# A change to a kernel

A Trainium2 kernel in Tile for eight cores. Each change is traced through the code before it is run; then its result is given, and at the end why.

## The inputs

From the reference program:

~~~python
kernel_name = 'mk_seq_postln_d1_jaxref_r4_91b065'
~~~

The reference program's inputs, by name, type and shape, before any split over the cores:

~~~text
L0_attn_hidden_states: bfloat16 [8, 1024, 256]
L0_attn_Wq: bfloat16 [256, 256]
L0_attn_bq: bfloat16 [256]
L0_attn_Wk: bfloat16 [256, 256]
L0_attn_bk: bfloat16 [256]
L0_attn_Wv: bfloat16 [256, 256]
L0_attn_bv: bfloat16 [256]
L0_attn_Wo: bfloat16 [256, 256]
L0_attn_bo: bfloat16 [256]
L0_ffn_ln1_g: bfloat16 [256]
L0_ffn_ln1_b: bfloat16 [256]
L0_ffn_w1: bfloat16 [1024, 256]
L0_ffn_b1: bfloat16 [1024]
L0_ffn_ln2_g: bfloat16 [1024]
L0_ffn_ln2_b: bfloat16 [1024]
L0_ffn_w2: bfloat16 [256, 1024]
L0_ffn_b2: bfloat16 [256]
~~~

## The kernel

This version passes the check below.

~~~python
from contextlib import ExitStack
import concourse.bass as bass
from concourse import mybir
from concourse.libnrt import (
    PhysicalAddress,
    get_dma_mask_from_physical,
    logical_to_physical_core_id,
)
ACT = mybir.ActivationFunctionType
ALU = mybir.AluOpType
AX = mybir.AxisListType
ENG = mybir.EngineType
BF16 = mybir.dt.bfloat16
F32 = mybir.dt.float32
EPS = 1e-5
CORES = ("core_a", "core_b", "hbm")
def input_shard_spec():
    return {
        "L0_attn_hidden_states": (CORES, None, None),
        "L0_ffn_w1": (CORES, None),
        "L0_ffn_w2": (None, CORES),
        "L0_ffn_ln2_g": (CORES,),
        "L0_ffn_ln2_b": (CORES,),
    }
def kernel(tc, ins, outs):
    nc = tc.nc
    out = outs[0]
    x = ins["L0_attn_hidden_states"]
    PE, DVE, SC, GP = nc.tensor, nc.vector, nc.scalar, nc.gpsimd
    with ExitStack() as ctx:
        cst = ctx.enter_context(tc.tile_pool(name="cst", bufs=1))
        ps_mm = ctx.enter_context(tc.tile_pool(name="psmm", bufs=8, space=bass.MemoryType.PSUM))
        def T(shape, dt, name):
            return cst.tile(shape, dt, name=name)
        def mm():
            return ps_mm.tile([128, 512], F32, name="mmps", tag="mm")
        def tpt():
            return ps_mm.tile([128, 2, 512], BF16, name="tpps", tag="mm")
        po_t = mm
        CHUNKS = [(t, 1) for t in range(8)]
        NCH = len(CHUNKS)
        recv = [T([128, 8, n * 256], BF16, "recv%d" % k) for k, (_, n) in enumerate(CHUNKS)]
        sc_all = T([128, 8, 2], F32, "sc_all")
        t1_all = T([128, 8, 2, 128], BF16, "t1_all")
        t2c = T([128, 8, 258], BF16, "t2c")
        DVE.memset(t2c[:, :, 256:257], 1.0 / 1024.0)
        DVE.memset(t2c[:, :, 257:258], -1.0 / 1024.0)
        p4_all = T([128, 8, 4], F32, "p4_all")
        shared = [sc_all[:], t1_all[:], t2c[:], p4_all[:]] + [r[:] for r in recv]
        ctx.enter_context(tc.manual_schedule())
        cc = ctx.enter_context(
            tc.collective(replica_groups=[list(range(8))], shared_outs=shared, sems=4 + NCH))
        sem_sc, sem_t1, sem_t2, sem_p4 = cc.sems[0:4]
        sem_o = cc.sems[4:]
        def peer(arm, r):
            base = arm.logical - arm.logical % 8
            phys = logical_to_physical_core_id(base + r, arm.node_id_4)
            return PhysicalAddress.from_phys(phys, node_id=arm.node_id_4), phys
        def push(arm, dst, src, sem, r):
            pa, phys = peer(arm, r)
            mask = get_dma_mask_from_physical(arm.pa.phys, phys)
            cc.remote_dma(dst, src, remote_sem=sem, pid=pa.pnc, routing_id=pa.rid, dma_engine_mask=mask)
            return bin(mask).count("1")
        def push_all(arm, dst, src, sem):
            near, far = [], []
            cross = 0
            for d in range(8):
                pa, phys = peer(arm, d)
                mask = get_dma_mask_from_physical(arm.pa.phys, phys)
                one = bass.Dst(dst, rid=pa.rid, pnc=pa.pnc, write_sem=sem.sem)
                if mask == 0xFFFF:
                    near.append(one)
                else:
                    far.append(one)
                    cross |= mask
            assert len(near) == 4 and len(far) == 4 and bin(cross).count("1") == 8
            cc.remote_dma_fused([
                bass.RemoteDMATransfer(dma_engine_mask=0xFFFF & ~cross, src=bass.Src(src), dsts=near),
                bass.RemoteDMATransfer(dma_engine_mask=cross, src=bass.Src(src), dsts=far),
            ])
        x_sb = T([128, 8, 256], BF16, "x_sb")
        xv = x[0, :, :].rearrange("(p t) d -> p t d", t=8)
        wn = {nm: T([128, 2, 256], BF16, nm + "_n") for nm in ("Wk", "Wv", "Wq", "Wo")}
        wsh = T([128, 512], BF16, "wsh")
        def wload(eng, nm):
            eng.dma_start(wn[nm][:], ins["L0_attn_" + nm][:, :].rearrange("(c p) d -> p c d", p=128))
        warm = T([128, 128], BF16, "warm")
        DVE.memset(warm[:], 0.0)
        bpad = T([128, 256], BF16, "bpad")
        DVE.memset(bpad[:], 0.0)
        off = {}
        vrowa = T([128, 128], BF16, "vrowa")
        DVE.memset(vrowa[:], 0.0)
        vrowb = T([128, 128], BF16, "vrowb")
        DVE.memset(vrowb[:], 0.0)
        bvrow = T([128, 256], BF16, "bvrow")
        DVE.memset(bvrow[:], 0.0)
        def rows(dst, eng, lst):
            r0 = 0
            for nm, n in lst:
                eng.dma_start(dst[r0:r0 + n, :], ins[nm][:].rearrange("(c p) -> c p", p=128))
                off[nm] = r0
                r0 += n
        wload(nc.scalar, "Wk")
        nc.sync.dma_start(x_sb[:, 0:2, :], xv[:, 0:2, :])
        nc.sync.dma_start(bpad[0:1, :], ins["L0_attn_bk"][:].unsqueeze(0))
        nc.scalar.dma_start(wsh[:, 256:512].rearrange("p (c h) -> p c h", c=2),
                            ins["L0_ffn_w2"][:, :].rearrange("(c p) h -> p c h", p=128))
        nc.sync.dma_start(wsh[:, 0:256], ins["L0_ffn_w1"][:, :])
        nc.sync.dma_start(x_sb[:, 2:4, :], xv[:, 2:4, :])
        nc.sync.dma_start(x_sb[:, 4:6, :], xv[:, 4:6, :])
        nc.sync.dma_start(x_sb[:, 6:8, :], xv[:, 6:8, :])
        rows(vrowa, nc.sync, [("L0_attn_bq", 2)])
        bo_b = T([128, 256], BF16, "bo_b")
        nc.sync.dma_start(bo_b[:], ins["L0_attn_bo"][:].partition_broadcast(128))
        wload(nc.sync, "Wq")
        nc.sync.dma_start(bvrow[0:1, :], ins["L0_attn_bv"][:].unsqueeze(0))
        wload(nc.sync, "Wv")
        wload(nc.sync, "Wo")
        rows(vrowb, nc.sync, [("L0_ffn_ln2_g", 1), ("L0_ffn_ln2_b", 1), ("L0_ffn_b2", 2), ("L0_ffn_ln1_g", 2),
                              ("L0_ffn_ln1_b", 2), ("L0_ffn_b1", 8)])
        SC.preload_act_table_set("natural_log_exp_and_others")
        ones = T([128, 128], BF16, "ones")
        DVE.memset(ones[:], 1.0)
        ones_f = T([128, 128], F32, "ones_f")
        DVE.memset(ones_f[:], 1.0)
        eps6 = T([128, 1], F32, "eps6")
        DVE.memset(eps6[:], 1e-6)
        inv1024 = T([128, 1], BF16, "inv1024")
        DVE.memset(inv1024[:], 1.0 / 1024.0)
        ident = T([128, 128], BF16, "ident")
        GP.memset(ident[:], 0.0)
        GP.affine_select(out=ident[:], in_=ident[:], compare_op=ALU.not_equal, fill=1.0, base=0,
                         pattern=[[-1, 128]], channel_multiplier=1)
        hm8 = T([128, 8], BF16, "hm8")
        GP.memset(hm8[:], 1.0)
        GP.affine_select(out=hm8[:], in_=hm8[:], compare_op=ALU.is_ge, fill=0.0, base=0,
                         pattern=[[-16, 8]], channel_multiplier=1)
        GP.affine_select(out=hm8[:], in_=hm8[:], compare_op=ALU.is_ge, fill=0.0, base=15,
                         pattern=[[16, 8]], channel_multiplier=-1)
        dsel = T([128, 1152], BF16, "dsel")
        DVE.memset(dsel[:], 0.0)
        wkT = T([128, 2, 256], BF16, "wkT")
        wvT = T([128, 2, 256], BF16, "wvT")
        wqT = T([128, 2, 256], BF16, "wqT")
        woT = T([128, 2, 256], BF16, "woT")
        xT = T([128, 2, 1024], BF16, "xT")
        k_sb = T([128, 8, 256], BF16, "k_sb")
        q_sb = T([128, 2, 1024], BF16, "q_sb")
        tps = {}
        def wt_pe(nm):
            tps[nm] = tpt()
            for dc in range(2):
                for c in range(2):
                    PE.transpose(tps[nm][:, dc, c * 128:(c + 1) * 128], wn[nm][:, c, dc * 128:(dc + 1) * 128], ident[:])
        def wo_pe():
            tps["Wo"] = mm()
            for dc in range(2):
                for c in range(2):
                    PE.matmul(tps["Wo"][:, dc * 256:(dc + 1) * 256], wn["Wo"][:, c, dc * 128:(dc + 1) * 128],
                              cmat[:, c, :], start=(c == 0), stop=(c == 1))
        def wo_cp(eng):
            copy(eng, woT[:].rearrange("p g d -> p (g d)"), tps["Wo"][:])
        mps = {}
        mbo = T([128, 1], F32, "mbo")
        mean = T([128, 8], F32, "mean")
        nm16 = T([128, 8], F32, "nm16")
        nmean = T([128, 8], F32, "nmean")
        vs = T([128, 8], F32, "vs")
        inv256 = T([128, 1], BF16, "inv256")
        DVE.memset(inv256[:], 1.0 / 256.0)
        bojunk = T([128, 256], BF16, "bojunk")
        VSC = (1.0 + EPS) ** 0.5 / 16.0
        def bo_mean():
            SC.activation(bojunk[:], bo_b[:], ACT.Copy, scale=1.0 / 256.0, accum_out=mbo[:])
        def x_mean(pr):
            if not mps:
                mps[0] = mm()
            for t in (2 * pr, 2 * pr + 1):
                for dc in range(2):
                    PE.matmul(mps[0][:, t:t + 1], xT[:, dc, t * 128:(t + 1) * 128], inv256[:],
                              start=(dc == 0), stop=(dc == 1))
        def mean_cp():
            DVE.tensor_scalar(mean[:], mps[0][:, 0:8], mbo[:], None, ALU.add)
        def mean_neg():
            GP.tensor_scalar(nm16[:], mean[:], -VSC, None, ALU.mult)
            GP.tensor_scalar(nmean[:], mean[:], -1.0, None, ALU.mult)
        def wt_cp(nm, dst, ev):
            copy(ev, dst[:], tps[nm][:, :, 0:256])
        def xt_pe(pr):
            tps[pr] = tpt()
            for tt in range(2):
                for dc in range(2):
                    PE.transpose(tps[pr][:, dc, tt * 128:(tt + 1) * 128],
                                 x_sb[:, pr * 2 + tt, dc * 128:(dc + 1) * 128], ident[:])
        def xt_cp(pr, ev):
            copy(ev, xT[:, :, pr * 256:(pr + 1) * 256], tps[pr][:, :, 0:256])
        kps, fr, fe = {}, {}, {}
        seen = {}
        def acc(key, total):
            seen[key] = seen.get(key, 0) + 1
            return dict(start=seen[key] == 1, stop=seen[key] == total, skip_group_check=True)
        def kt(pr):
            if pr not in kps:
                kps[pr] = mm()
            return kps[pr]
        def k_bias(pr):
            for tt in range(2):
                PE.matmul(kt(pr)[:, tt * 256:(tt + 1) * 256], ones[:], bpad[:], **acc(("k", pr), 6))
        def k_half(pr, tt):
            t = pr * 2 + tt
            sl = slice(t * 128, (t + 1) * 128)
            o = kt(pr)[:, tt * 256:(tt + 1) * 256]
            for dc in range(2):
                PE.matmul(o, xT[:, dc, sl], wkT[:, dc, :], **acc(("k", pr), 6))
        def f_exp(key):
            fe[key] = T([128, 512], BF16, "fe%s" % str(key).replace(", ", "_").strip("()"))
            SC.activation(fe[key][:], fr[key][0][:], ACT.Exp, scale=fr[key][1])
        def k_relu(pr, eng=SC):
            r = T([128, 512], F32, "frk%d" % pr)
            if eng is SC:
                SC.activation(r[:], kps[pr][:], ACT.Relu, scale=-1.0)
            else:
                DVE.tensor_scalar(r[:], kps[pr][:], 0.0, None, ALU.min)
            fr[pr] = (r, -1.0 if eng is SC else 1.0)
        def k_max(pr):
            DVE.scalar_tensor_tensor(out=k_sb[:, pr * 2:pr * 2 + 2, :].rearrange("p t d -> p (t d)"), in0=kps[pr][:],
                                     scalar=1.0, in1=fe[pr][:], op0=ALU.add, op1=ALU.max)
        hps = mm()
        ksps = mm()
        def h_acc(t):
            for g in range(2):
                PE.matmul(ksps[:, g:g + 1], k_sb[:, t, g * 128:(g + 1) * 128], ones[:, 0:1],
                          **acc("ks", 16))
            for c in range(2):
                PE.matmul(hps[:, c * 256:(c + 1) * 256], x_sb[:, t, c * 128:(c + 1) * 128], k_sb[:, t, :],
                          **acc("h", 16))
        qps = {}
        def q_proj(n, g):
            pq = mm()
            qps[n, g] = pq
            ns = slice(n * 512, (n + 1) * 512)
            gs = slice(g * 128, (g + 1) * 128)
            for dc in range(2):
                PE.matmul(pq[:], wqT[:, dc, gs], xT[:, dc, ns], start=(dc == 0), stop=(dc == 1))
        def q_relu(n, g, eng=SC):
            r = T([128, 512], F32, "frq%d%d" % (n, g))
            p = qps[n, g]
            if eng is SC:
                SC.activation(r[:], p[:], ACT.Relu, scale=-1.0, bias=nbq[:, g:g + 1])
            else:
                DVE.tensor_scalar(r[:], p[:], bq[:, g:g + 1], 0.0, ALU.add, ALU.min)
            fr[n, g] = (r, -1.0 if eng is SC else 1.0)
        def q_max(n, g):
            DVE.scalar_tensor_tensor(out=q_sb[:, g, n * 512:(n + 1) * 512], in0=qps[n, g][:], scalar=bq1[:, g:g + 1],
                                     in1=fe[n, g][:], op0=ALU.add, op1=ALU.max)
        absum = T([128, 2], F32, "absum")
        junk = T([128, 256], BF16, "junk")
        sc_send = T([128, 2], F32, "sc_send")
        cmat = T([128, 2, 256], BF16, "cmat")
        hm = T([128, 8, 16], BF16, "hm")
        hmf = hm[:].rearrange("p a b -> p (a b)")
        emat = T([128, 4, 16, 16], BF16, "emat")
        emv = emat[:].rearrange("p c (g b) i -> p c g (b i)", g=2)
        nhalf = T([128, 8], F32, "nhalf")
        cola = T([128, 4], F32, "cola")
        colb = T([128, 16], F32, "colb")
        nbq = T([128, 2], F32, "nbq")
        bq1 = T([128, 2], F32, "bq1")
        bq = cola[:, 0:2]
        ksb = T([128, 2], BF16, "ksb")
        krow = T([128, 256], BF16, "krow")
        DVE.memset(krow[:], 0.0)
        xb = T([128, 8, 256], BF16, "xb")
        lnb = T([128, 1], BF16, "lnb")
        def col(nm, i=0, n=1):
            return colb[:, off[nm] + i:off[nm] + i + n]
        h_sb = T([128, 2, 256], BF16, "h_sb")
        kvm = T([128, 2, 128], BF16, "kvm")
        m_sb = T([128, 2, 256], BF16, "m_sb")
        qn = T([128, 2, 1024], BF16, "qn")
        s2 = T([128, 2], F32, "s2")
        delta = T([128, 2], F32, "delta")
        thr = T([128, 2], F32, "thr")
        nthr = T([128, 2], F32, "nthr")
        gd = T([128, 1], F32, "gd")
        thi = T([128, 512], BF16, "thi")
        tlo = T([128, 512], BF16, "tlo")
        tq = T([128, 512], BF16, "tq")
        t1s = T([128, 2, 128], BF16, "t1s")
        t2s = T([128, 256], BF16, "t2s")
        t2raw = T([128, 256], BF16, "t2raw")
        p4s = T([128, 4], F32, "p4s")
        hn = T([128, 8, 256], BF16, "hn")
        xc = T([128, 8, 256], F32, "xc")
        hT = T([128, 2, 1024], BF16, "hT")
        rin = T([128, 2, 8], F32, "rin")
        rr = T([128, 2, 8], F32, "rr")
        rho = T([128, 8], F32, "rho")
        s4 = T([128, 4], F32, "s4")
        ccol = T([128, 4], BF16, "ccol")
        crow = T([128, 256], F32, "crow")
        t2f = T([128, 256], BF16, "t2f")
        py = {}
        sc4 = T([128, 4, 2], F32, "sc4")
        sc2 = T([128, 2, 2], F32, "sc2")
        def scales(k):
            if k == 0:
                GP.tensor_tensor(out=sc4[:], in0=sc_all[:, 0:4, :], in1=sc_all[:, 4:8, :], op=ALU.add)
                GP.tensor_tensor(out=sc2[:], in0=sc4[:, 0:2, :], in1=sc4[:, 2:4, :], op=ALU.add)
                GP.tensor_tensor(out=s2[:], in0=sc2[:, 0, :], in1=sc2[:, 1, :], op=ALU.add)
                GP.tensor_scalar(thr[:], s2[:], 0.5 / 262144.0, 0.5e-5, ALU.mult, ALU.max)
            elif k == 1:
                GP.tensor_scalar(nthr[:], s2[:], -0.5 / 262144.0, -0.5e-5, ALU.mult, ALU.min)
            else:
                GP.tensor_scalar(delta[:], s2[:], 1.0 / 262144.0, 1e-5, ALU.mult, ALU.max)
        def quant(i, step, eng=GP):
            sl = slice(i * 256, (i + 1) * 256)
            w = wsh[:, sl]
            if step == 0:
                eng.tensor_scalar(thi[:, sl], w, thr[:, i:i + 1], None, ALU.is_gt)
            elif step == 1:
                eng.tensor_scalar(tlo[:, sl], w, nthr[:, i:i + 1], None, ALU.is_lt)
            else:
                eng.tensor_tensor(out=tq[:, sl], in0=thi[:, sl], in1=tlo[:, sl], op=ALU.subtract)
        dns, lns, zs, zbs = {}, {}, {}, {}
        def den(n):
            dns[n] = mm()
            k = 0
            for g in range(2):
                for c in range(4):
                    o = c * 256 + g * 128
                    PE.matmul(dns[n][:, 0:128], dsel[:, o:o + 128], q_sb[:, g, (n * 4 + c) * 128:(n * 4 + c + 1) * 128],
                              start=(k == 0), stop=(k == 7))
                    k += 1
        def z_ln(n):
            lns[n] = T([128, 128], F32, "lnz%d" % n)
            SC.activation(lns[n][:], dns[n][:, 0:128], ACT.Ln, bias=eps6[:])
        def z_exp(n):
            zs[n] = T([128, 128], BF16, "zz%d" % n)
            SC.activation(zs[n][:], lns[n][:], ACT.Exp, scale=-1.0)
        def z_add(n):
            lns[n] = T([128, 128], F32, "zr%d" % n)
            DVE.tensor_scalar(lns[n][:], dns[n][:, 0:128], 1e-6, None, ALU.add)
        def z_rec(n):
            DVE.reciprocal(out=lns[n][:], in_=lns[n][:])
        def z_cp(n, eng=None):
            zs[n] = T([128, 128], BF16, "zc%d" % n)
            (eng or DVE).tensor_copy(zs[n][:], lns[n][:])
        def zb(n, pr):
            zbs[n, pr] = mm()
            for g in range(2):
                for cc_ in range(2):
                    o = g * 256 + cc_ * 128
                    PE.matmul(zbs[n, pr][:, o:o + 128], emv[:, pr * 2 + cc_, g, :], zs[n][:], start=True, stop=True)
        def qn_mul(n, pr):
            ns = slice(n * 512 + pr * 256, n * 512 + (pr + 1) * 256)
            DVE.tensor_tensor(out=qn[:, :, ns], in0=q_sb[:, :, ns],
                              in1=zbs[n, pr][:].rearrange("p (g t) -> p g t", g=2), op=ALU.mult)
        def x_bo(t, eng=GP):
            eng.tensor_tensor(out=xb[:, t, :], in0=x_sb[:, t, :], in1=bo_b[:], op=ALU.add)
        def y_pre(pr):
            if pr not in py:
                py[pr] = mm()
            PE.matmul(py[pr][:], ident[:], xb[:, pr * 2:pr * 2 + 2, :].rearrange("p t d -> p (t d)"),
                      **acc(("y", pr), 5))
        def y_mm(t):
            if t // 2 not in py:
                py[t // 2] = mm()
            o = py[t // 2][:, (t % 2) * 256:(t % 2 + 1) * 256]
            for g in range(2):
                PE.matmul(o, qn[:, g, t * 128:(t + 1) * 128], m_sb[:, g, :], **acc(("y", t // 2), 5))
        def yt(t):
            return py[t // 2][:, (t % 2) * 256:(t % 2) * 256 + 256]
        yjunk = [T([128, 256], BF16, "yjunk%d" % t) for t in range(8)]
        def y_var(t):
            SC.activation(yjunk[t][:], yt(t), ACT.Square, scale=VSC, bias=nm16[:, t:t + 1], accum_out=vs[:, t:t + 1])
        nmr = T([128, 8], F32, "nmr")
        hts = {}
        def ht_pe(p, dc, n=2):
            hts[p, dc] = tpt()
            for i in range(n):
                PE.transpose(hts[p, dc][:, 0, i * 128:(i + 1) * 128], hn[:, p * 2 + i, dc * 128:(dc + 1) * 128], ident[:])
        def ht_cp(p, dc, eng, n=2):
            o = hT[:, dc, p * 256:p * 256 + n * 128]
            if eng is SC:
                SC.activation(o, hts[p, dc][:, 0, 0:n * 128], ACT.Identity,
                              scale=col("L0_ffn_ln1_g", dc), bias=col("L0_ffn_ln1_b", dc))
            else:
                DVE.tensor_scalar(o, hts[p, dc][:, 0, 0:n * 128], col("L0_ffn_ln1_g", dc), col("L0_ffn_ln1_b", dc),
                                  ALU.mult, ALU.add)
        def y_nmr(a, b, eng=GP):
            eng.tensor_tensor(out=nmr[:, a:b], in0=nmean[:, a:b], in1=rr[:, 1, a:b], op=ALU.mult)
        def y_norm(t, eng=None):
            if eng is SC:
                SC.activation(hn[:, t, :], yt(t), ACT.Identity, scale=rr[:, 1, t:t + 1], bias=nmr[:, t:t + 1])
            else:
                DVE.tensor_scalar(hn[:, t, :], yt(t), mean[:, t:t + 1], rr[:, 1, t:t + 1], ALU.subtract, ALU.mult)
        def r_pow(a, b):
            GP.tensor_tensor(out=rr[:, 1, a:b], in0=rin[:, 1, a:b], in1=nhalf[:, 0:b - a], op=ALU.pow)
        def rin1(a, b, eng=DVE):
            eng.tensor_scalar(rin[:, 1, a:b], vs[:, a:b], EPS * EPS, None, ALU.add)
        def rin0(a, b, eng=DVE):
            eng.tensor_scalar(rin[:, 0, a:b], vs[:, a:b], 1.0 / (1.0 + EPS), EPS, ALU.mult, ALU.add)
        def rho0(a, b):
            GP.tensor_tensor(out=rr[:, 0, a:b], in0=rin[:, 0, a:b], in1=nhalf[:, 0:b - a], op=ALU.pow)
        def rho1(a, b):
            GP.tensor_tensor(out=rho[:, a:b], in0=rin[:, 1, a:b], in1=rr[:, 1, a:b], op=ALU.mult)
        def rho2(a, b):
            GP.tensor_tensor(out=rho[:, a:b], in0=rho[:, a:b], in1=rr[:, 0, a:b], op=ALU.mult)
        def x1_mul(t, eng=GP):
            if eng is DVE:
                DVE.tensor_scalar(xc[:, t, :], hn[:, t, :], rho[:, t:t + 1], None, ALU.mult)
            elif eng is SC:
                SC.activation(xc[:, t, :], hn[:, t, :], ACT.Copy, scale=rho[:, t:t + 1])
            else:
                GP.tensor_tensor(out=xc[:, t, :], in0=hn[:, t, :], in1=rho[:, t:t + 1].to_broadcast([128, 256]),
                                 op=ALU.mult)
        def x1_add(t, eng=GP):
            eng.tensor_tensor(out=xc[:, t, :], in0=xc[:, t, :], in1=crow[:], op=ALU.add)
        def x1_res(t):
            DVE.scalar_tensor_tensor(out=xc[:, t, :], in0=hn[:, t, :], scalar=rho[:, t:t + 1], in1=crow[:],
                                     op0=ALU.mult, op1=ALU.add)
        gT = T([128, 8, 1024], BF16, "gT")
        g2 = T([128, 8, 1024], BF16, "g2")
        osb = [T([128, n * 256], BF16, "osb%d" % k) for k, (_, n) in enumerate(CHUNKS)]
        nv = T([128, 8], F32, "nv")
        rs = T([128, 8], F32, "rs")
        sz = T([128, 8], F32, "sz")
        rf = T([128, 8], F32, "rf")
        pfs = {}
        def f1(a, b, j):
            pfs[a, j] = mm()
            for dc in range(2):
                PE.matmul(pfs[a, j][:, 0:b - a], t1_all[:, j, dc, :], hT[:, dc, a:b], start=(dc == 0), stop=(dc == 1))
        def gelu(a, b, j):
            SC.activation(gT[:, j, a:b], pfs[a, j][:, 0:b - a], ACT.Gelu, scale=delta[:, 0:1],
                          bias=col("L0_ffn_b1", j))
        def gsq(a, b, j, eng):
            if eng is SC:
                SC.activation(g2[:, j, a:b], gT[:, j, a:b], ACT.Square)
            else:
                eng.tensor_tensor(out=g2[:, j, a:b], in0=gT[:, j, a:b], in1=gT[:, j, a:b], op=ALU.mult)
        po = {}
        def f2(t, j):
            if t not in po:
                po[t] = mm()
            PE.matmul(po[t][:, 0:258], gT[:, j, t * 128:(t + 1) * 128], t2c[:, j, 0:258],
                      **acc(("o", t), 16))
        def f2s(t, js):
            if t not in po:
                po[t] = mm()
            for j in js:
                PE.matmul(po[t][:, 258:259], g2[:, j, t * 128:(t + 1) * 128], t2c[:, j, 256:257],
                          **acc(("o", t), 16))
        zt = {}
        for t in range(8):
            zt[t] = T([128, 257], F32, "zt_%d" % t)
            DVE.memset(zt[t][:, 256:257], 16.0 * EPS ** 0.5)
        def t_nv(t):
            DVE.tensor_scalar(nv[:, t:t + 1], po[t][:, 256:257], po[t][:, 257:258], po[t][:, 258:259],
                              ALU.mult, ALU.add)
        def t_rs(a, b):
            GP.tensor_tensor(out=rs[:, a:b], in0=vv[:, a:b], in1=nhalf[:, 0:b - a], op=ALU.pow)
        vv = T([128, 8], F32, "vv")
        def t_vv(a, b, eng=DVE):
            eng.tensor_scalar(vv[:, a:b], nv[:, a:b], EPS, EPS, ALU.add, ALU.max)
        def t_z(t):
            DVE.scalar_tensor_tensor(out=zt[t][:, 0:256], in0=po[t][:, 0:256], scalar=rs[:, t:t + 1], in1=xc[:, t, :],
                                     op0=ALU.mult, op1=ALU.add)
        def t_sq(t, eng):
            c = slice(t, t + 1)
            if eng is SC:
                jk = T([128, 257], F32, "jkt%d" % t)
                SC.activation(jk[:], zt[t][:], ACT.Square, scale=0.0625, accum_out=sz[:, c])
            else:
                jk = T([128, 256], F32, "jkv%d" % t)
                DVE.tensor_tensor_reduce(out=jk[:], in0=zt[t][:, 0:256], in1=zt[t][:, 0:256], scale=1.0 / 256.0,
                                         scalar=EPS, op0=ALU.mult, op1=ALU.add, accum_out=sz[:, c])
        def t_rf(*ts):
            c = slice(ts[0], ts[-1] + 1)
            GP.tensor_tensor(out=rf[:, c], in0=sz[:, c], in1=nhalf[:, 0:len(ts)], op=ALU.pow)
        def t_c(t, eng):
            k = [i for i, (a, n) in enumerate(CHUNKS) if a <= t < a + n][0]
            o = osb[k][:, (t - CHUNKS[k][0]) * 256:(t - CHUNKS[k][0] + 1) * 256]
            if eng is SC:
                SC.activation(o, zt[t][:, 0:256], ACT.Copy, scale=rf[:, t:t + 1])
            else:
                eng.tensor_scalar(o, zt[t][:, 0:256], rf[:, t:t + 1], None, ALU.mult)
        ov = out[:, :, :].rearrange("r (p t) d -> p r t d", t=8)
        def ship(k):
            t0, n = CHUNKS[k]
            ts = slice(t0, t0 + n)
            for arm in tc.SwitchCoreId([ENG.Pool, ENG.SP], n=256):
                r = arm.logical % 8
                if r:
                    push(arm, recv[k][:, r, :], osb[k][:], sem_o[k], 0)
                else:
                    cc.wait_entry_barrier(synchronizes=[recv[k][:]])
                    nc.sync.dma_start(ov[:, 0, ts, :], osb[k][:].rearrange("p (t d) -> p t d", t=n))
                    total = sum(bin(get_dma_mask_from_physical(peer(arm, s)[1], arm.pa.phys)).count("1")
                                for s in range(1, 8))
                    cc.wait_inc(sem_o[k], total, acquire=[recv[k][:]])
                    nc.sync.dma_start(ov[:, 1:8, ts, :], recv[k][:, 1:8, :].rearrange("p r (t d) -> p r t d", t=n))
        pt = {}
        def pe_pa():
            pt["pa"] = mm()
            PE.matmul(pt["pa"][:, 0:2], ones_f[:], absum[:], start=True, stop=True)
        def pe_tpv():
            pt["tpv"] = tpt()
            PE.transpose(pt["tpv"][:, 0, 0:128], vrowa[:], ident[:])
        def pe_t1():
            pt["t1"] = tpt()
            for dc in range(2):
                PE.transpose(pt["t1"][:, dc, 0:128], tq[:, dc * 128:(dc + 1) * 128], ident[:])
        def pe_colb():
            pt["colb"] = tpt()
            PE.transpose(pt["colb"][:, 0, 0:128], vrowb[:], ident[:])
        def pe_pkr():
            pt["pkr"] = mm()
            for g in range(2):
                PE.matmul(pt["pkr"][0:1, g * 128:(g + 1) * 128], ksb[:, g:g + 1], ident[:], start=True, stop=True)
        def pe_pkv():
            pt["pkv"] = mm()
            for g in range(2):
                gs = slice(g * 128, (g + 1) * 128)
                for dc in range(2):
                    PE.matmul(pt["pkv"][:, gs], wvT[:, dc, gs], h_sb[:, dc, gs], start=(dc == 0), stop=False)
                PE.matmul(pt["pkv"][:, gs], bvrow[:, gs], krow[:, gs], start=False, stop=True)
        def kvmask():
            for g in range(2):
                DVE.tensor_tensor(out=kvm[:, g, :], in0=pt["pkv"][:, g * 128:(g + 1) * 128], in1=hmf, op=ALU.mult)
        def pe_pm():
            pt["pm"] = mm()
            for g in range(2):
                PE.matmul(pt["pm"][:, g * 256:(g + 1) * 256], kvm[:, g, :], woT[:, g, :], start=True, stop=True)
        def pe_p2():
            pt["p2"] = mm()
            for c in range(2):
                PE.matmul(pt["p2"][:, 0:256], tq[:, 256 + c * 128:256 + (c + 1) * 128], cmat[:, c, :],
                          start=(c == 0), stop=(c == 1))
        def pe_pp1():
            if "pp" not in pt:
                pt["pp"] = mm()
            for c in range(2):
                PE.matmul(pt["pp"][:, c:c + 1], t2raw[:, c * 128:(c + 1) * 128], lnb[:], start=True, stop=True)
        def pe_pp2():
            if "pp" not in pt:
                pt["pp"] = mm()
            for c in range(2):
                PE.matmul(pt["pp"][:, 2 + c:3 + c], t2s[:, c * 128:(c + 1) * 128], inv1024[:], start=True, stop=True)
        def pe_pb(qi):
            if "pb" not in pt:
                pt["pb"] = mm()
            for c in range(2):
                PE.matmul(pt["pb"][:, qi * 256:(qi + 1) * 256],
                          ccol[:, qi * 2 + c:qi * 2 + c + 1].to_broadcast([128, 128]), cmat[:, c, :],
                          start=(c == 0), stop=(c == 1))
        def dummy(n):
            if "keep" not in pt:
                pt["keep"] = mm()
            for _ in range(n):
                PE.matmul(pt["keep"][:, 0:128], warm[:], warm[:], start=True, stop=True)
        def warm_up(n):
            w_ = mm()
            for _ in range(n):
                PE.matmul(w_[:, 0:128], warm[:], warm[:], start=True, stop=True)
        def copy(eng, o, i_):
            if eng is SC:
                SC.copy(o, i_)
            else:
                eng.tensor_copy(o, i_)
        def h_cp(eng):
            copy(eng, h_sb[:].rearrange("p c d -> p (c d)"), hps[:])
        def m_cp(eng):
            copy(eng, m_sb[:].rearrange("p g d -> p (g d)"), pt["pm"][:])
        def krow_cp(eng):
            copy(eng, krow[0:1, :], pt["pkr"][0:1, 0:256])
        def t1_cp(eng):
            copy(eng, t1s[:], pt["t1"][:, :, 0:128])
        def colb_cp(eng):
            copy(eng, colb[:], pt["colb"][:, 0, 0:16])
        def t2raw_cp(eng):
            copy(eng, t2raw[:], pt["p2"][:, 0:256])
        def crow_cp(eng):
            copy(eng, crow[:], pt["pb"][:, 0:256])
        def make_emat():
            DVE.tensor_copy(emat[:], ident[:].rearrange("p (c r) -> p c r", r=32)[:, :, 0:16].unsqueeze(3)
                            .to_broadcast([128, 4, 16, 16]))
        def make_cmat():
            GP.memset(cmat[:], -1.0 / 256.0)
            for c in range(2):
                GP.affine_select(out=cmat[:, c, :], in_=cmat[:, c, :], compare_op=ALU.not_equal,
                                 fill=1.0 - 1.0 / 256.0, base=c * 128, pattern=[[-1, 256]], channel_multiplier=1)
        def make_hm():
            GP.tensor_copy(hm[:], hm8[:].unsqueeze(2).to_broadcast([128, 8, 16]))
        def w_abs(i):
            SC.activation(junk[:], wsh[:, i * 256:(i + 1) * 256], ACT.Abs, accum_out=absum[:, i:i + 1])
        def make_dsel():
            DVE.tensor_tensor(
                out=dsel[:].rearrange("p (c r) -> p c r", r=288)[:, :, 0:272]
                .rearrange("p c (g s) -> p c g s", g=2)[:, :, :, 0:8],
                in0=hm8[:].unsqueeze(1).unsqueeze(1).to_broadcast([128, 4, 2, 8]),
                in1=ksps[:, 0:2].unsqueeze(1).unsqueeze(3).to_broadcast([128, 4, 2, 8]), op=ALU.mult)
        def t2s_scale(eng):
            if eng is SC:
                SC.activation(t2s[:], pt["p2"][:, 0:256], ACT.Identity, scale=gd[:])
            else:
                DVE.tensor_scalar(t2s[:], pt["p2"][:, 0:256], gd[:], None, ALU.mult)
        def send_sc():
            for arm in tc.SwitchCoreId([ENG.Pool], n=256):
                push_all(arm, sc_all[:, arm.logical % 8, :], sc_send[:], sem_sc)
            cc.wait_inc(sem_sc, 64, acquire=[sc_all[:]])
        def send_t1():
            for arm in tc.SwitchCoreId([ENG.Pool], n=256):
                push_all(arm, t1_all[:, arm.logical % 8, :, :], t1s[:], sem_t1)
            cc.wait_inc(sem_t1, 64, acquire=[t1_all[:]])
        def send_p4():
            for arm in tc.SwitchCoreId([ENG.Pool], n=256):
                push_all(arm, p4_all[:, arm.logical % 8, :], p4s[:], sem_p4)
            cc.wait_inc(sem_p4, 64, acquire=[p4_all[:]])
        def send_t2():
            for arm in tc.SwitchCoreId([ENG.Pool], n=256):
                push_all(arm, t2c[:, arm.logical % 8, 0:256], t2f[:], sem_t2)
            cc.wait_inc(sem_t2, 64, acquire=[t2c[:]])
        def sum_p4():
            DVE.tensor_reduce(out=s4[:], in_=p4_all[:].rearrange("p r f -> p f r"), op=ALU.add, axis=AX.X)
        def ccol_a():
            DVE.scalar_tensor_tensor(out=ccol[:, 0:2], in0=s4[:, 0:2], scalar=delta[:, 1:2],
                                     in1=col("L0_ffn_b2", 0, 2), op0=ALU.mult, op1=ALU.add)
        def ccol_b():
            DVE.tensor_copy(ccol[:, 2:4], s4[:, 2:4])
        def make_t2f():
            DVE.tensor_tensor(out=t2f[:], in0=t2s[:], in1=pt["pb"][:, 256:512], op=ALU.subtract)
        make_hm()
        make_cmat()
        make_emat()
        w_abs(0)
        warm_up(2)
        warm_up(17)
        xt_pe(0)
        k_bias(0)
        xt_cp(0, DVE)
        k_bias(3)
        wt_pe("Wk")
        wt_cp("Wk", wkT, DVE)
        w_abs(1)
        k_bias(1)
        xt_pe(1)
        x_bo(1, GP)
        pe_pa()
        k_half(0, 1)
        xt_cp(1, DVE)
        DVE.tensor_copy(sc_send[:], pt["pa"][:, 0:2])
        bo_mean()
        xt_pe(2)
        k_half(0, 0)
        xt_pe(3)
        x_bo(5, DVE)
        xt_cp(2, DVE)
        k_bias(2)
        x_bo(7, DVE)
        send_sc()
        k_relu(0, SC)
        xt_cp(3, DVE)
        GP.memset(nhalf[:], -0.5)
        wt_pe("Wq")
        wt_cp("Wq", wqT, DVE)
        k_half(2, 1)
        f_exp(0)
        pe_tpv()
        k_half(2, 0)
        k_half(1, 1)
        k_relu(2, SC)
        x_bo(0, GP)
        k_half(1, 0)
        scales(0)
        q_proj(0, 0)
        scales(1)
        k_relu(1, SC)
        quant(0, 0, GP)
        quant(0, 1, GP)
        quant(0, 2, GP)
        x_bo(4, DVE)
        DVE.tensor_copy(cola[:], pt["tpv"][:, 0, 0:4])
        k_max(0)
        k_half(3, 1)
        k_half(3, 0)
        q_proj(0, 1)
        f_exp(2)
        q_relu(0, 0, DVE)
        h_acc(1)
        h_acc(0)
        k_max(2)
        quant(1, 0, DVE)
        f_exp(1)
        wt_pe("Wv")
        quant(1, 1, GP)
        k_relu(3, SC)
        h_acc(5)
        q_proj(1, 0)
        f_exp(3)
        f_exp((0, 0))
        DVE.tensor_scalar(nbq[:], cola[:, 0:2], -1.0, None, ALU.mult)
        k_max(1)
        q_relu(0, 1, SC)
        q_relu(1, 0, SC)
        DVE.tensor_scalar(bq1[:], cola[:, 0:2], 1.0, None, ALU.add)
        f_exp((0, 1))
        h_acc(2)
        pe_t1()
        h_acc(3)
        k_max(3)
        h_acc(6)
        h_acc(4)
        pe_colb()
        t1_cp(DVE)
        x_bo(6, DVE)
        h_acc(7)
        q_max(0, 0)
        make_dsel()
        DVE.tensor_copy(ksb[:], ksps[:, 0:2])
        wo_pe()
        pe_pkr()
        colb_cp(DVE)
        q_max(0, 1)
        wt_cp("Wv", wvT, DVE)
        x_bo(2, GP)
        x_mean(1)
        scales(2)
        f_exp((1, 0))
        den(0)
        h_cp(SC)
        q_max(1, 0)
        krow_cp(SC)
        x_bo(3, GP)
        DVE.tensor_copy(lnb[:], col("L0_ffn_ln2_b"))
        DVE.tensor_tensor(out=gd[:], in0=col("L0_ffn_ln2_g"), in1=delta[:, 1:2], op=ALU.mult)
        wo_cp(SC)
        z_ln(0)
        pe_pkv()
        z_exp(0)
        q_proj(1, 1)
        kvmask()
        quant(1, 2, GP)
        q_relu(1, 1, SC)
        pe_p2()
        zb(0, 0)
        pe_pm()
        m_cp(SC)
        x_mean(0)
        t2raw_cp(DVE)
        qn_mul(0, 0)
        x_mean(3)
        x_mean(2)
        zb(0, 1)
        y_pre(0)
        t2s_scale(SC)
        y_mm(0)
        y_mm(1)
        mean_cp()
        qn_mul(0, 1)
        pe_pp1()
        pe_pp2()
        f_exp((1, 1))
        send_t1()
        y_pre(1)
        mean_neg()
        y_mm(3)
        DVE.tensor_copy(p4s[:], pt["pp"][:, 0:4])
        q_max(1, 1)
        y_mm(2)
        y_var(0)
        y_var(1)
        rin1(0, 2, DVE)
        send_p4()
        y_var(3)
        y_var(2)
        warm_up(8)
        den(1)
        y_pre(3)
        y_pre(2)
        r_pow(0, 2)
        rin1(2, 4, GP)
        y_nmr(0, 2, GP)
        r_pow(2, 4)
        z_ln(1)
        sum_p4()
        rin0(0, 2, DVE)
        rho1(0, 4)
        rin0(2, 4, GP)
        y_nmr(2, 4, GP)
        rho0(0, 4)
        ccol_a()
        ccol_b()
        pe_pb(1)
        y_norm(0)
        pe_pb(0)
        z_exp(1)
        y_norm(1)
        ht_pe(0, 1)
        ht_cp(0, 1, SC)
        ht_pe(0, 0)
        y_norm(3)
        rho2(0, 4)
        zb(1, 0)
        zb(1, 1)
        ht_cp(0, 0, DVE)
        f1(0, 256, 0)
        y_norm(2, SC)
        qn_mul(1, 0)
        ht_pe(1, 0)
        make_t2f()
        SC.preload_act_table_set("gelu_and_others")
        send_t2()
        ht_pe(1, 1)
        ht_cp(1, 0, DVE)
        ht_cp(1, 1, DVE)
        crow_cp(DVE)
        y_mm(4)
        y_mm(5)
        f1(0, 512, 5)
        y_var(5)
        y_var(4)
        f1(256, 512, 0)
        qn_mul(1, 1)
        gelu(0, 512, 5)
        rin1(4, 6, DVE)
        f1(0, 512, 7)
        y_mm(6)
        r_pow(4, 6)
        f1(0, 512, 4)
        f1(0, 512, 6)
        x1_res(1)
        f1(0, 512, 1)
        gelu(256, 512, 0)
        f1(0, 512, 2)
        gelu(0, 512, 7)
        gsq(0, 512, 5, DVE)
        f1(0, 512, 3)
        gelu(0, 512, 6)
        f2(0, 5)
        y_nmr(4, 6, DVE)
        x1_res(2)
        gelu(0, 512, 1)
        y_norm(4)
        y_norm(5)
        gsq(0, 512, 6, DVE)
        x1_res(0)
        rin0(4, 6, GP)
        f2(0, 6)
        gsq(0, 512, 1, DVE)
        f2(1, 7)
        gelu(0, 256, 0)
        f2(0, 7)
        ht_pe(2, 1)
        gelu(0, 512, 3)
        ht_pe(2, 0)
        f2(0, 1)
        x1_res(3)
        y_mm(7)
        ht_cp(2, 0, DVE)
        gelu(0, 512, 2)
        ht_cp(2, 1, DVE)
        f2(0, 0)
        f2(1, 0)
        gelu(0, 512, 4)
        f2(1, 1)
        f2(0, 3)
        f2(1, 3)
        f2(1, 6)
        gsq(0, 512, 7, GP)
        f2(1, 5)
        f2(1, 2)
        f2(0, 2)
        y_var(7)
        y_var(6)
        gsq(0, 512, 3, DVE)
        gsq(0, 512, 2, DVE)
        f2(3, 0)
        gsq(0, 512, 4, DVE)
        f2(2, 7)
        f1(512, 768, 2)
        f2(1, 4)
        gsq(0, 512, 0, GP)
        f2s(0, range(8))
        f2(0, 4)
        t_nv(0)
        f2s(1, range(8))
        f1(512, 768, 0)
        f1(512, 768, 7)
        f2(2, 1)
        f2(2, 0)
        f2s(3, range(8))
        gelu(512, 768, 2)
        t_nv(1)
        f2s(2, range(8))
        f2(3, 3)
        rin1(6, 8, GP)
        f2(2, 5)
        r_pow(6, 8)
        f2(3, 2)
        t_vv(0, 2, DVE)
        t_rs(0, 2)
        f2(3, 7)
        rin0(6, 8, DVE)
        rho1(4, 8)
        rho0(4, 8)
        rho2(4, 8)
        f2(3, 5)
        f1(512, 768, 3)
        f2(3, 4)
        f2(2, 3)
        gelu(512, 768, 7)
        y_nmr(6, 8, DVE)
        f2(3, 1)
        gsq(512, 768, 2, DVE)
        y_norm(6, SC)
        f2(3, 6)
        y_norm(7, SC)
        f2(2, 2)
        f2(2, 6)
        f2(2, 4)
        t_z(0)
        t_z(1)
        t_sq(0, SC)
        ht_pe(3, 0)
        t_sq(1, DVE)
        t_nv(3)
        f1(512, 768, 6)
        ht_pe(3, 1)
        f1(512, 768, 1)
        gelu(512, 768, 0)
        f1(512, 768, 4)
        t_rf(0, 1)
        gelu(512, 768, 3)
        t_nv(2)
        ht_cp(3, 0, SC)
        gsq(512, 768, 7, DVE)
        f2(5, 7)
        t_vv(2, 4, DVE)
        f1(512, 768, 5)
        f2(5, 3)
        t_rs(2, 4)
        t_c(1, DVE)
        ht_cp(3, 1, DVE)
        f2(4, 7)
        gelu(512, 768, 6)
        gelu(512, 768, 4)
        t_c(0, DVE)
        f1(768, 1024, 1)
        gelu(512, 768, 5)
        ship(1)
        f2(4, 6)
        f1(768, 1024, 5)
        gsq(512, 768, 0, GP)
        t_z(3)
        gelu(512, 768, 1)
        t_z(2)
        f2(4, 0)
        f1(768, 1024, 6)
        t_sq(2, SC)
        gsq(512, 768, 6, SC)
        gsq(512, 768, 5, DVE)
        gsq(512, 768, 4, GP)
        f2(4, 1)
        ship(0)
        gsq(512, 768, 3, SC)
        f2(5, 6)
        f2(4, 5)
        f2(5, 4)
        t_sq(3, DVE)
        f2(5, 5)
        x1_res(5)
        f2(5, 0)
        t_rf(2, 3)
        f2(5, 1)
        f2(4, 2)
        x1_res(6)
        gelu(768, 1024, 6)
        x1_mul(7, GP)
        gsq(512, 768, 1, DVE)
        t_c(2, DVE)
        f2(5, 2)
        f2(4, 3)
        gelu(768, 1024, 5)
        t_c(3, DVE)
        f2s(5, range(8))
        t_nv(5)
        f2(4, 4)
        gelu(768, 1024, 1)
        f2s(4, range(8))
        ship(2)
        f1(768, 1024, 7)
        gelu(768, 1024, 7)
        t_nv(4)
        f1(768, 1024, 3)
        t_vv(4, 6, DVE)
        x1_add(7, GP)
        t_rs(4, 6)
        gsq(768, 1024, 5, GP)
        f2(6, 1)
        gelu(768, 1024, 3)
        f1(768, 1024, 0)
        f2(7, 1)
        f2(7, 6)
        gsq(768, 1024, 1, DVE)
        f2(6, 7)
        f1(768, 1024, 2)
        x1_res(4)
        f1(768, 1024, 4)
        f2(6, 3)
        f2(7, 7)
        f2(6, 5)
        f2(7, 3)
        ship(3)
        gsq(768, 1024, 6, DVE)
        gelu(768, 1024, 0)
        gsq(768, 1024, 7, DVE)
        gelu(768, 1024, 2)
        gelu(768, 1024, 4)
        t_z(4)
        f2(6, 6)
        gsq(768, 1024, 0, DVE)
        gsq(768, 1024, 3, GP)
        f2(6, 0)
        f2(7, 0)
        f2(7, 5)
        t_sq(4, DVE)
        gsq(768, 1024, 2, SC)
        f2(6, 4)
        f2(6, 2)
        t_z(5)
        t_rf(4)
        t_sq(5, SC)
        gsq(768, 1024, 4, DVE)
        f2s(6, range(8))
        f2s(7, range(8))
        t_c(4, DVE)
        f2(7, 4)
        f2(7, 2)
        warm_up(14)
        t_nv(6)
        t_vv(6, 7, DVE)
        t_rf(5)
        ship(4)
        t_nv(7)
        t_rs(6, 7)
        t_vv(7, 8, DVE)
        t_z(6)
        t_sq(6, DVE)
        t_c(5, SC)
        t_rs(7, 8)
        t_z(7)
        ship(5)
        t_rf(6)
        t_sq(7, SC)
        t_rf(7)
        t_c(6, DVE)
        t_c(7, SC)
        ship(6)
        ship(7)
~~~

## The check

Each version is built for the chip and then run in the instruction-level simulator with its race detector on. The run must end, and the outputs must be finite and agree with the reference within bounds. A version can fail by a data race, a semaphore race, a deadlock, NaN or inf, wrong values, a read of memory that it has not written, or a refusal by the build. The simulator fills memory that was never written with NaN and refuses most reads of bytes that still belong to an earlier tile. Tile gives a tile its slot at its first write; tiles of one tag take their slots in the order in which the code first writes them, while other ready work may be reordered; a deadlock over slots is found when the kernel is built. The race detector takes semaphore waits and drains, with what follows from them, as order. Queue order serves between TensorE's matmuls and transposes, except in the row-tile case below; on another engine it does not order a compute instruction's write after an earlier compute instruction's read, whatever the distance. It also counts as data races, when nothing orders them, two engines on one PSUM bank and 32-partition quadrant, reads included; two matmuls from different row tiles of one tiling mode into one bank and quadrant; and two Pool instructions in which different Q7 cores both read or both write the same 16 partitions, the cores being counted from each operand's start partition. A wait on an engine's compute instruction covers its earlier compute instructions. Most reads of SBUF or PSUM bytes last written under another tensor's name are refused, padding included.

## Change 1, to the kernel above

~~~diff
--- before.py
+++ after.py
@@ -88,6 +88,7 @@
         DVE.memset(warm[:], 0.0)
         bpad = T([128, 256], BF16, "bpad")
         DVE.memset(bpad[:], 0.0)
+        DVE.memset(bpad[32:33, :], 1.0)
         off = {}
         vrowa = T([128, 128], BF16, "vrowa")
         DVE.memset(vrowa[:], 0.0)
@@ -213,19 +214,19 @@
             o = kt(pr)[:, tt * 256:(tt + 1) * 256]
             for dc in range(2):
                 PE.matmul(o, xT[:, dc, sl], wkT[:, dc, :], **acc(("k", pr), 6))
+        xe, mn = {}, {}
         def f_exp(key):
             fe[key] = T([128, 512], BF16, "fe%s" % str(key).replace(", ", "_").strip("()"))
-            SC.activation(fe[key][:], fr[key][0][:], ACT.Exp, scale=fr[key][1])
-        def k_relu(pr, eng=SC):
-            r = T([128, 512], F32, "frk%d" % pr)
-            if eng is SC:
-                SC.activation(r[:], kps[pr][:], ACT.Relu, scale=-1.0)
-            else:
-                DVE.tensor_scalar(r[:], kps[pr][:], 0.0, None, ALU.min)
-            fr[pr] = (r, -1.0 if eng is SC else 1.0)
-        def k_max(pr):
-            DVE.scalar_tensor_tensor(out=k_sb[:, pr * 2:pr * 2 + 2, :].rearrange("p t d -> p (t d)"), in0=kps[pr][:],
-                                     scalar=1.0, in1=fe[pr][:], op0=ALU.add, op1=ALU.max)
+            SC.activation(fe[key][:], mn[key][:], ACT.Exp)
+        def f_min(key, eng=DVE):
+            mn[key] = T([128, 512], BF16, "mn%s" % str(key).replace(", ", "_").strip("()"))
+            eng.tensor_scalar(mn[key][:], xe[key][:], 1.0, -1.0, ALU.min, ALU.add)
+        def k_ev(pr, eng=SC):
+            xe[pr] = T([128, 512], BF16, "xek%d" % pr)
+            copy(eng, xe[pr][:], kps[pr][:])
+        def k_max(pr, eng=DVE):
+            eng.tensor_tensor(out=k_sb[:, pr * 2:pr * 2 + 2, :].rearrange("p t d -> p (t d)"), in0=xe[pr][:],
+                              in1=fe[pr][:], op=ALU.max)
         hps = mm()
         ksps = mm()
         def h_acc(t):
@@ -243,17 +244,14 @@
             gs = slice(g * 128, (g + 1) * 128)
             for dc in range(2):
                 PE.matmul(pq[:], wqT[:, dc, gs], xT[:, dc, ns], start=(dc == 0), stop=(dc == 1))
-        def q_relu(n, g, eng=SC):
-            r = T([128, 512], F32, "frq%d%d" % (n, g))
-            p = qps[n, g]
+        def q_ev(n, g, eng=SC):
+            xe[n, g] = T([128, 512], BF16, "xeq%d%d" % (n, g))
             if eng is SC:
-                SC.activation(r[:], p[:], ACT.Relu, scale=-1.0, bias=nbq[:, g:g + 1])
+                SC.activation(xe[n, g][:], qps[n, g][:], ACT.Identity, bias=bq1[:, g:g + 1])
             else:
-                DVE.tensor_scalar(r[:], p[:], bq[:, g:g + 1], 0.0, ALU.add, ALU.min)
-            fr[n, g] = (r, -1.0 if eng is SC else 1.0)
-        def q_max(n, g):
-            DVE.scalar_tensor_tensor(out=q_sb[:, g, n * 512:(n + 1) * 512], in0=qps[n, g][:], scalar=bq1[:, g:g + 1],
-                                     in1=fe[n, g][:], op0=ALU.add, op1=ALU.max)
+                DVE.tensor_scalar(xe[n, g][:], qps[n, g][:], bq1[:, g:g + 1], None, ALU.add)
+        def q_max(n, g, eng=DVE):
+            eng.tensor_tensor(out=q_sb[:, g, n * 512:(n + 1) * 512], in0=xe[n, g][:], in1=fe[n, g][:], op=ALU.max)
         absum = T([128, 2], F32, "absum")
         junk = T([128, 256], BF16, "junk")
         sc_send = T([128, 2], F32, "sc_send")
@@ -661,7 +659,8 @@
         k_bias(2)
         x_bo(7, DVE)
         send_sc()
-        k_relu(0, SC)
+        k_ev(0, SC)
+        f_min(0, DVE)
         xt_cp(3, DVE)
         GP.memset(nhalf[:], -0.5)
         wt_pe("Wq")
@@ -671,59 +670,64 @@
         pe_tpv()
         k_half(2, 0)
         k_half(1, 1)
-        k_relu(2, SC)
+        k_ev(2, SC)
+        f_min(2, DVE)
         x_bo(0, GP)
         k_half(1, 0)
         scales(0)
         q_proj(0, 0)
         scales(1)
-        k_relu(1, SC)
+        k_ev(1, SC)
+        f_min(1, DVE)
         quant(0, 0, GP)
         quant(0, 1, GP)
         quant(0, 2, GP)
         x_bo(4, DVE)
         DVE.tensor_copy(cola[:], pt["tpv"][:, 0, 0:4])
-        k_max(0)
+        k_max(0, DVE)
         k_half(3, 1)
         k_half(3, 0)
         q_proj(0, 1)
         f_exp(2)
-        q_relu(0, 0, DVE)
+        q_ev(0, 0, DVE)
+        f_min((0, 0), DVE)
         h_acc(1)
         h_acc(0)
-        k_max(2)
+        k_max(2, DVE)
         quant(1, 0, DVE)
         f_exp(1)
         wt_pe("Wv")
         quant(1, 1, GP)
-        k_relu(3, SC)
+        k_ev(3, SC)
+        f_min(3, DVE)
         h_acc(5)
         q_proj(1, 0)
         f_exp(3)
         f_exp((0, 0))
-        DVE.tensor_scalar(nbq[:], cola[:, 0:2], -1.0, None, ALU.mult)
-        k_max(1)
-        q_relu(0, 1, SC)
-        q_relu(1, 0, SC)
+        k_max(1, DVE)
+        q_ev(0, 1, SC)
+        f_min((0, 1), DVE)
+        q_ev(1, 0, SC)
+        f_min((1, 0), DVE)
         DVE.tensor_scalar(bq1[:], cola[:, 0:2], 1.0, None, ALU.add)
         f_exp((0, 1))
         h_acc(2)
         pe_t1()
         h_acc(3)
-        k_max(3)
+        k_max(3, DVE)
         h_acc(6)
         h_acc(4)
         pe_colb()
         t1_cp(DVE)
         x_bo(6, DVE)
         h_acc(7)
-        q_max(0, 0)
+        q_max(0, 0, DVE)
         make_dsel()
         DVE.tensor_copy(ksb[:], ksps[:, 0:2])
         wo_pe()
         pe_pkr()
         colb_cp(DVE)
-        q_max(0, 1)
+        q_max(0, 1, DVE)
         wt_cp("Wv", wvT, DVE)
         x_bo(2, GP)
         x_mean(1)
@@ -731,7 +735,7 @@
         f_exp((1, 0))
         den(0)
         h_cp(SC)
-        q_max(1, 0)
+        q_max(1, 0, DVE)
         krow_cp(SC)
         x_bo(3, GP)
         DVE.tensor_copy(lnb[:], col("L0_ffn_ln2_b"))
@@ -743,7 +747,8 @@
         q_proj(1, 1)
         kvmask()
         quant(1, 2, GP)
-        q_relu(1, 1, SC)
+        q_ev(1, 1, SC)
+        f_min((1, 1), DVE)
         pe_p2()
         zb(0, 0)
         pe_pm()
@@ -768,7 +773,7 @@
         mean_neg()
         y_mm(3)
         DVE.tensor_copy(p4s[:], pt["pp"][:, 0:4])
-        q_max(1, 1)
+        q_max(1, 1, DVE)
         y_mm(2)
         y_var(0)
         y_var(1)
~~~

### Trace

1. The diff, hunk by hunk.
- `DVE.memset(bpad[32:33, :], 1.0)` is added between the zero fill of `bpad` and the DMA of `L0_attn_bk` into row 0.
- `f_exp` now reads `mn[key]` with no scale. `k_relu` is replaced by `k_ev` (PSUM to a bf16 `xek`), `f_min` makes a bf16 `mn`, and `k_max` becomes a two-input max over `xe` and `fe`.
- `q_relu` is replaced by `q_ev`, which reads `qps` and `bq1`. `q_max` no longer reads PSUM or `bq1`.
- In the schedule each relu call becomes an ev call plus `f_min(..., DVE)`. The write of `nbq` is removed. The write of `bq1` keeps its place.

2. `bpad`. Does row 32 change more than is meant? `k_bias` runs `PE.matmul(..., ones[:], bpad[:], ...)`, and `ones` is 128 by 128 of 1.0. The product therefore gives every output row the sum over partitions of `bpad`, which is bk + 1. Row 0 is the DMA's, row 32 is the constant, and the rest are zero. `bpad[32:33, :]` starts on a quadrant boundary. The zero fill and the row memset overlap on one engine, and Tile orders overlapping writes from access history. The DMA writes row 0 only, after the zero fill. So `kps` holds k + 1, closed by `ones[:], bpad[:]`.

3. The arithmetic for k. `k_ev` gives xe = k + 1. `f_min` has `1.0, -1.0, ALU.min, ALU.add`, which gives min(k + 1, 1) - 1 = min(k, 0). `f_exp` gives exp(min(k, 0)), and `k_max` gives max(k + 1, exp(min(k, 0))).
With k = 2: xe = 3, mn = 0, fe = 1, max = 3. With k = -1: xe = 0, mn = -1, fe = 0.368, max = 0.368. The old code gave the same numbers. Rounding xe to bf16 adds an error of roughly 0.4 percent near 1, while `k_sb` was bf16 already. This does not look like a failure.

4. Accumulation counts. `acc(("k", pr), 6)` still sees 2 calls from `k_bias` and 4 from `k_half`, so start and stop are unaltered. The K = 128 contraction is also unaltered.

5. The arithmetic for q. In both branches `q_ev` adds `bq1[:, g:g + 1]` to `qps[n, g]`, so xe = q + bq + 1, and `f_min` and `q_max` follow as for k. This is right provided that `bq1` holds bq + 1 when `q_ev` runs.

6. Who writes `bq1` before its first read? It is declared as `bq1 = T([128, 2], F32, "bq1")` in the pool `cst` with bufs=1, with no memset. Its only write is `DVE.tensor_scalar(bq1[:], cola[:, 0:2], 1.0, None, ALU.add)`.
The schedule in the order of the code is:
- `DVE.tensor_copy(cola[:], pt["tpv"][:, 0, 0:4])`
- `k_max(0, DVE)`, then `q_proj(0, 1)` and `f_exp(2)`
- `q_ev(0, 0, DVE)`, which reads `bq1[:, 0:1]`
- `f_min((0, 0), DVE)`
- later `f_exp((0, 0))` and `k_max(1, DVE)`
- `q_ev(0, 1, SC)`, which reads `bq1[:, 1:2]`
- `q_ev(1, 0, SC)`, which reads `bq1[:, 0:1]`
- only then the write of `bq1`.

Three of the four q evictions come before the write; only `q_ev(1, 1, SC)` comes after it.

7. Could another order save it? In the old code `q_relu(0, 0, DVE)` read `bq = cola[:, 0:2]`, which was written earlier. The two ScalarE calls read `nbq`, written just before them. `bq1` was read first by `q_max(0, 0)`, after its write. The change moves the read of `bq1` forward and leaves the write behind.
Tile derives dependencies from the access history as the code is traced. A read traced before any write gets no RAW edge; the later write becomes a write after a read and must wait for those reads. Besides, `tc.manual_schedule()` is in force, and the DVE queue is in order: `q_ev(0, 0, DVE)` is issued ahead of the `bq1` write on the same engine. No schedule that respects these edges fills `bq1` first.

8. What does the read meet? Tile gives a tile its slot at its first write, and at `q_ev(0, 0, DVE)` `bq1` has none. The access is to bytes never written under that name, whether it is caught on the missing slot or as NaN fill in memory. If the NaN were let through, it would run on into `xe`, but the read itself comes earlier.

9. The remaining places, first the order of each new tile. `k_ev(0, SC)` writes `xek0`, `f_min(0, DVE)` reads it and writes `mn0`, and `f_exp(0)` follows further down. The same holds for keys 2, 1, 3, (0, 0), (0, 1), (1, 0) and (1, 1); each `f_exp` stands after its `f_min`, and each max after its `f_exp`. Names such as `mn0_0` and `mn0` are distinct.

10. Does the DVE queue stall on an added `f_min`? `f_min(1, DVE)` waits for `k_ev(1, SC)`, which waits for the `k_half(1, ...)` matmuls. Those need `xt_cp(1, DVE)` and `wt_cp("Wk", wkT, DVE)`, both earlier on DVE. `f_min((1, 0), DVE)` waits for `q_proj(1, 0)`, which stands behind `h_acc(5)`, which needs `k_max(2, DVE)`, also earlier. There is no cycle. PSUM tiles are now released at the eviction, sooner than before, and the first-write order of tag "mm" is unaltered.

11. Legality and space. `f_min` and the maxes work in SBUF on DVE. The evictions have one PSUM input and a bf16 SBUF output. Eight 2 KiB fp32 tiles go, and sixteen 1 KiB bf16 tiles come, so the total stays level. `nbq` is left with neither a writer nor a reader.

12. Weighing. The algebra, queue order, space and accumulation hold. The read of `bq1` in `q_ev(0, 0, DVE)` before its only write is certain on every schedule and is met first; NaN further on would be its consequence. The forecast is a failure by a read of memory never written.

Verdict before the run: it reads memory that it has not written, or goes out of bounds (chance of passing: 3 in 100).

### Result

The version read memory that it had not written, or went out of bounds.

~~~text
concourse.bass_interp.WorkerFailure: Worker process crashed during simulation: 1 (exit code 1), 2 (exit code 1), 3 (exit code 1), 4 (exit code 1), 5 (exit code 1), 6 (exit code 1), 7 (exit code 1), 8 (exit code 1)
Worker 1 raised RuntimeError: Attempt to read data for sbuf tensor bq1_204 (id: 60) accessed memory that's uninitialized
(The other workers' errors are in this exception's `raised`, and on stderr.)
~~~

## Trying a fix

Step 6 of the trace found this fault: the tensor `bq1_204` of the message is `bq1`, and `q_ev(0, 0, DVE)` is its first reader, ahead of its only write. The write has to stand between the copy into `cola` and that call. No other new tile has the slip.

~~~diff
--- before.py
+++ after.py
@@ -685,4 +685,5 @@
         x_bo(4, DVE)
         DVE.tensor_copy(cola[:], pt["tpv"][:, 0, 0:4])
+        DVE.tensor_scalar(bq1[:], cola[:, 0:2], 1.0, None, ALU.add)
         k_max(0, DVE)
         k_half(3, 1)
@@ -710,5 +711,4 @@
         q_ev(1, 0, SC)
         f_min((1, 0), DVE)
-        DVE.tensor_scalar(bq1[:], cola[:, 0:2], 1.0, None, ALU.add)
         f_exp((0, 1))
         h_acc(2)
~~~

The moved write reads `cola` just after its copy and precedes all four `q_ev` calls, so every read of `bq1` gains a producer edge. No PSUM first write moves, and no DVE wait closes a cycle, since `cola` depends only on `pe_tpv()`. What remains is a fault the first hid: bf16 rounding of k + 1 and q + bq + 1 before the subtraction of 1, likely within the bounds. Chance of passing: 88 in 100.

The patched version passed the check.

The run confirms the patch for the simulator only, as the patched version was not run on a chip. It cures the fault: every `q_ev` now reads a filled `bq1`. Nothing of the change is given up, though the write now stands ahead of `k_max(0, DVE)` on the DVE queue. The rounding named in the forecast stayed within the bounds. `nbq` and `bq` are left without a reader and could go. The `bpad` row was not tested alone.

## Why change 1 failed

The rule that decides the case is that most reads of a tile before its write are refused. It is a rule of the check, and the dependencies that Tile derives follow the order of the code, so Tile by itself makes no read wait for a write that stands after it. Before the change, `cola` and `nbq` served the relus, and `bq1` was first read in `q_max(0, 0)`. In those three evictions a chip would add whatever the bytes of `bq1` held in place of bq + 1.

The trace in hindsight. The forecast was right, by the right cause. Step 6 decided it by listing the calls in order, and the recount confirms its three early evictions. One detail is wrong: step 2 says that the group in `kps` is closed by `ones[:], bpad[:]`, but each `k_bias` stands before its `k_half` calls, so those matmuls open the group. The sum is k + 1 all the same, and the forecast does not rest on it. Step 8 left open whether a missing slot or unwritten bytes would be caught; the error came in simulation, for uninitialized memory, so the build had let the read through. The patched version keeps the `bpad` row of ones and the bf16 evictions, so the doubts in steps 2, 3 and 10 are settled together, for the simulator only.

To carry over. When a rewrite folds a precomputed bias into an earlier instruction, find the one line that writes that bias and check that it stands before the earliest new read, not just before the old one.
